# A change to a kernel

A Trainium2 kernel in raw Bass. Each change is traced through the code before it is run; then its result is given, and at the end why.

## The inputs

From the reference program:

~~~python
kernel_name = 'mk_xattn_ffn_d1_seqx_r8_e2d1ea'
~~~

The reference program's inputs, by name, type and shape:

~~~text
x: float32 [4, 256, 128]
ctx_768: float32 [4, 1601, 96]
L0_xattn_Wq: float32 [128, 512]
L0_xattn_Wk: float32 [96, 512]
L0_xattn_Wv: float32 [96, 512]
L0_xattn_Wo: float32 [512, 128]
L0_xattn_bo: float32 [128]
L0_ffn_router_w: float32 [128, 8]
L0_ffn_router_b: float32 [8]
L0_ffn_sw1: float32 [128, 256]
L0_ffn_sb1: float32 [256]
L0_ffn_sw2: float32 [256, 128]
L0_ffn_sb2: float32 [128]
L0_ffn_rw1: float32 [8, 128, 256]
L0_ffn_rb1: float32 [8, 256]
L0_ffn_rw2: float32 [8, 256, 128]
L0_ffn_rb2: float32 [8, 128]
~~~

## The kernel

This version passes the check below. Parts that the changes do not touch are left out, as marked.

~~~python
from contextlib import ExitStack
import concourse.bass as bass
from concourse import mybir
P = 128
WARM = 13
REST_0 = 8
REST_1 = 7
REST_2 = 6
TOP = 2
RING = 4
SCORE_BANKS = 3
LAG = 2
LEAD = 2.5
SLOTS = 7
ALU = mybir.AluOpType
ACT = mybir.ActivationFunctionType
F32 = mybir.dt.float32
F32R = mybir.dt.float32r
AX = mybir.AxisListType
LN_EPS = 1e-5
def key_units(chunks):
    return [list(range(c, min(c + 2, chunks))) for c in range(0, chunks, 2)]
PE_US = {"scores": 0.7, "v": 0.7, "values": 0.43, "max": 0.19, "g": 0.71, "shift": 0.44, "sums": 0.43, "y": 1.75,
         "yt": 0.22, "xt": 0.22, "xn": 0.5, "router": 1.35, "wrow": 0.44}
DVE_US = {"max": 0.51, "g": 1.45, "shift": 0.72, "y": 0.5, "yt": 1.4, "xt": 0.95,
          "xn": 1.5, "router": 0.5, "rank": 2.6, "wrow": 0.7, "stats": 1.0, "quotient": 1.2, "add": 1.2}
EXP_US, COPY_US, TILING_US, HOP_US, ADDED_US = 0.6, 0.6, 0.2, 0.08, 3.0
def plan(batches, pairs, chunks, heads_per_pair, tiles, blocks, halves, experts):
    units = key_units(chunks)
    n_units = len(units)
    order = [(b, p) for b in range(batches) for p in range(pairs)]
# ... lines 32 to 51 left out
            tasks.insert(8, ("m", 1))
            rest = [("v0", c) for c in range(n_v0, chunks)]
            tasks += rest[:2] + [("shift", b, p)] + rest[2:-2] + [("g",) + order[1]] + rest[-2:]
            start = len(tasks)
    last_max = {t[1:3]: n + 1 for n, t in enumerate(tasks) if t[0] == "max"}
    shifts = order[1:]
    behind = {(1, 2): [("ring", ("y",))], (3, 2): [("ring", ("yt",))], (5, 2): [("norm",)],
              (2, 3): [("ring", ("xt",))], (3, 3): [("ring", ("router",)), ("exp",)],
              (4, 3): [("rank",), ("best",)], (3, 6): [("ring", ("wrow",))]}
    main, held = [], []
    for n, (b, p) in enumerate(order):
        for u, unit in enumerate(units):
            for j, c in enumerate(unit):
# ... lines 65 to 76 left out
            for ago in (2, 3, 6):
                if n < ago:
                    continue
                qb, qp = order[n - ago]
                half = (qb + 1) * halves // batches - 1
                for x in behind.get((u, ago), []):
                    name = x[1][0] if x[0] == "ring" else x[0]
                    if qp == pairs - 1 and name in ("y", "yt", "xt"):
                        main.append(("ring", (name, qb)))
                    elif qp == pairs - 1 and name == "norm":
                        main.append((name, qb))
                    elif qp == pairs - 1 and (qb + 1) % (batches // halves) == 0:
                        main.append(("ring", (name, half)) if x[0] == "ring" else (name, half))
        main += held + [("sums", (b, p))] * (0 < n < len(order) - 1)
        held = []
    def event(task):
        return task if task[0] in ("v0", "stats", "normal", "m") else ("ring", task)
# ... lines 94 to 99 left out
    def ready(task):
        return max_end.get(task[1:3], 0.0) if task[0] == "shift" else 0.0
# ... lines 102 to 124 left out
    last, apart = None, 0
    v_at = [i for i, x in enumerate(main) if x[0] == "ring" and x[1][0] == "v"] + [len(main) + 9]
    for i, x in enumerate(main):
        kind, w = x
# ... lines 129 to 173 left out
        last = kind
    return out
def expert_order(half, experts):
    return [experts] + list(range(experts)) if half == 0 else list(range(experts)) + [experts]
def plan_experts(experts, chunks, halves, last_pair):
    b = last_pair[0]
    last = halves - 1
    per = (experts + 1) * chunks
    parts = [(None,)] * last + [(0, 1)]
    amid = {0: [("sums", last_pair), ("quotient", last_pair + (0,)), ("quotient", last_pair + (1,))], 2: [("ring", ("y", b))], 4: [("ring", ("xt", b))],
            5: [("ring", ("router", last)), ("exp", last)], 6: [("rank", last), ("best", last)], 8: [("ring", ("wrow", last))]}
    behind = {2: [("ring", ("yt", b))], 3: [("norm", b)]}
    out, n, waiting, weighted = [], 0, [], []
    for h in range(halves):
        for turn, e in enumerate(expert_order(h, experts)):
            new = list(range(n, n + chunks))
            out += [("first", i) for i in new]
            if e < experts:
                out.append(("ring", ("spread", h, e)))
            out += [("weigh", i) for i in new if e < experts]
            if h == 0:
                out += amid.get(turn, [])
            out += [("split", i) for i in weighted]
            weighted = new
            waiting.append(new)
            if len(waiting) > LAG:
                out += [("second", (i, part)) for i in waiting.pop(0) for part in parts[i // per]]
            if h and turn == LAG - 1:
                out.append(("out", (h - 1, None)))
            if h and turn == LAG:
                out.append(("ring", ("back", h - 1, None)))
            if h == 0:
                out += behind.get(turn, [])
            n += chunks
    out += [("split", i) for i in weighted]
    rest = [i for new in waiting for i in new]
    out += [("second", (i, 0)) for i in rest] + [("out", (last, 0))]
    out += [("second", (i, 1)) for i in rest[:-chunks]] + [("ring", ("back", last, 0))]
    out += [("second", (i, 1)) for i in rest[-chunks:]]
    return out + [("out", (last, 1)), ("ring", ("back", last, 1))]
def build(nc, x, ctxT, WqkT, Wv, Wo, bo, router_w, router_b, sw1, sb1, sw2, sb2, rw1, rb1, rw2, rb2, out):
    B, S, D = x.shape
    C, L = ctxT.shape[1:]
    INNER = Wv.shape[1]
    E, _, H = rw1.shape
    DH = 64
    HEADS = INNER // DH
    PAIRS = HEADS // 2
    T = S // P
    NT = B * T
    FULL = L // P
    REST = L - FULL * P
    CH = FULL + 1
    UNITS = key_units(CH)
    NU = len(UNITS)
    ROWC = C
    BLOCKS = 4
    BW = -(-L // BLOCKS)
    BW += BW % 2
    SCALE = float(DH) ** -0.5
    NE = E + 1
    HK = H // P
    HALF = 512
    NHALF = B * S // HALF
    TH = HALF // P
    WLO = 32
    assert D == P and 2 * DH == P and 0 < REST <= P and C + 1 <= P
    steps = plan(B, PAIRS, CH, 2, T, BLOCKS, NHALF, NE) + plan_experts(E, HK, NHALF, (B - 1, PAIRS - 1))
    ring_list = [w for kind, w in steps if kind == "ring"]
    ring_no = {w: k for k, w in enumerate(ring_list)}
    sorts = [[w for w in ring_list if w[0] == name] for name in ("v", "back")]
    sorts.append([w for w in ring_list if w[0] not in ("v", "back", "spread")])
    nth = {w: k for some in sorts for k, w in enumerate(some)}
    O_BANK = 7
# ... lines 248 to 250 left out
    for n, (kind, w) in enumerate(steps):
# ... lines 252 to 259 left out
    def quarter(i):
        return slice(i * BW, min((i + 1) * BW, L))
    def unit_no(b, p, u):
        return (b * PAIRS + p) * NU + u
    with ExitStack() as ctx:
        def sb(name, shape, dt=F32):
            return ctx.enter_context(nc.sbuf_tensor(name, shape, dt))
        def sem(name):
            return ctx.enter_context(nc.semaphore(name))
        ident = sb("ident", [P, P])
        x_sb = sb("x_sb", [P, NT, D])
        x1 = x_sb
        xn = sb("xn", [P, NT, D])
# ... lines 273 to 276 left out
        shift = sb("shift", [P, NT])
# ... lines 278 to 297 left out
        wo_sb = sb("wo_sb", [P, PAIRS, D])
# ... lines 299 to 301 left out
        wv_sb = probs[0:C, SLOTS - 1, 0, :]
        work = sb("work", [P, 2, 2 * PAIRS * S])
        psum_keys = work[:, 0, :].rearrange("p (a b c) -> p a b c", a=2, b=2)
        ones = sb("ones", [P, DH])
        rden = sb("rden", [P, S])
        oT = work[:, 1, :].rearrange("p (a b c) -> p a b c", a=2, b=PAIRS)
        yT = sb("yT", [P, S])
        bias_rows = sb("bias_rows", [NE * HK + 1, P])
        biasT = sb("biasT", [P, NE * HK + 1])
        w1_sb = work[:].rearrange("p a b -> p (a b)")[:, 0:NE * H].rearrange("p (e h) -> p e h", e=NE)
        w1_hi = sb("w1_hi", [D, NE, H], F32R)
        w1_lo = sb("w1_lo", [D, NE, H], F32R)
        w2_hi = sb("w2_hi", [P, NE, HK, D], F32R)
        w2_sb = raw[:].rearrange("p (e k d) -> p e k d", e=NE, k=HK)
        rw_sb = sb("rw_sb", [D, E])
        rw_hi = sb("rw_hi", [D, E], F32R)
        rw_lo = sb("rw_lo", [D, E], F32R)
        rb_sb = sb("rb_sb", [P, E])
        b2_rows = sb("b2_rows", [P, D])
        select = sb("select", [P, E], F32R)
        selectf = sb("selectf", [P, E])
        logit = sb("logit", [P, TH, E])
        neg_lmax = sb("neg_lmax", [P, TH])
        lexp = sb("lexp", [P, TH, E])
        lsum = sb("lsum", [P, TH])
        rsum = sb("rsum", [P, TH])
# ... lines 328 to 331 left out
        wrow = early[:].rearrange("p (t r) -> p t r", t=NT)
        wT = m_all[:].rearrange("d a h c -> d (a h c)")[:, 0:B * S]
        w_hi = sb("w_hi", [P, TH, E], F32R)
        outT = xn[:].rearrange("p t d -> p (t d)")
        out_sb = x_sb
        HID = (B * PAIRS * NU - NU) % SLOTS
        hid = probs[:, HID:HID + 2].rearrange("p a b c -> p (a b) c")
        HIDW = (HID + 2) % SLOTS
# ... lines 340 to 342 left out
        SPLITS = hid_hi.shape[1]
        def w2_lo(e):
            per = L // (HK * D)
            t = (ctxT_hi_all, ctxT_lo_all)[e // per]
            return t[:, B % 2, e % per * HK * D:(e % per + 1) * HK * D].rearrange("p (k d) -> p k d", k=HK)
        ps = ctx.enter_context(nc.psum_tensor("ps", [P, 8, 512], F32))
        def chunk_no(b, p, u, j):
            return (b * PAIRS + p) * CH + UNITS[u][j]
        def s_bank(n):
            return ps[:, n % SCORE_BANKS, :]
        def ring(k):
            return ps[:, ring_banks[k], :]
        o_bank = ps[:, O_BANK, 0:S]
        sums_bank = ps[:, O_BANK, S:2 * S]
        HB = 3
        def out_bank(h, part):
            return ps[:, 3, :] if part is None else ps[:, (O_BANK, 3)[part], 0:S]
        def tokens(h, part):
            return slice(h * HALF, (h + 1) * HALF) if part is None else slice(h * HALF + part * S, h * HALF + part * S + S)
# ... lines 362 to 364 left out
        wrow_zero = sem("wrow_zero")
        v_taken = sem("v_taken")
        s_ctx0, s_wqk1 = [sem(f"loaded_ctx0_{i}") for i in range(BLOCKS)], sem("loaded_wqk1")
        s_wqk, s_x0, s_x, s_wv = sem("loaded_wqk"), sem("loaded_x0"), sem("loaded_x"), sem("loaded_wv")
        s_ctx = [sem(f"loaded_ctx{b}") for b in range(B)]
        s_wo, s_bias, s_w1, s_w2 = sem("loaded_wo"), sem("loaded_bias"), sem("loaded_w1"), sem("loaded_w2")
        s_rw, s_b2 = sem("loaded_router"), sem("loaded_b2")
        pool_done = sem("pool_done")
        consts_ready = sem("consts_ready")
        w_split = sem("w_split")
        rstd_ready = sem("rstd_ready")
        var_ready = sem("var_ready")
        dve_done = sem("dve_done")
        setup_filled = sem("setup_filled")
        setup_taken = sem("setup_taken")
        xn0_ready, xn_ready = sem("xn0_ready"), sem("xn_ready")
        s_bias_turned = sem("bias_turned")
        ring_filled = sem("ring_filled")
        ring_taken = sem("ring_taken")
        sums_filled, sums_taken = sem("sums_filled"), sem("sums_taken")
# ... lines 385 to 388 left out
        summed = sem("summed")
# ... lines 390 to 398 left out
        def sums_done(b, p):
            return sums_taken, 2 * (b * PAIRS + p) + 2
        def taken(w):
            if w[0] == "v":
                return v_taken, nth[w] + 1
            if w[0] == "back":
                return out_ready, nth[w] + 1
            if w[0] == "spread":
                return hidw_ready, weighed[items.index((w[1], w[2], HK - 1))]
            return ring_taken, nth[w] + 1
        def activations(n):
            return hid[:, n % 4, :] if items[n][1] == E else hid_w[:, n % 8, :]
        def m_parts(i):
            bank, n = ((0, 1), (2, PAIRS - 1))[i]
            hi, lo = (m.rearrange("p (a two) c -> p two a c", two=2)[:, :, i:i + n, :] for m in (m_hi, m_lo))
            return hi, lo, ps[:, bank:bank + 2, 0:n * C].rearrange("p two (a c) -> p two a c", a=n)
        block = ctx.enter_context(nc.Block())
        items = [(h, e, k) for h in range(NHALF) for e in expert_order(h, E) for k in range(HK)]
        NI = len(items)
        LAST_LO = NI - 2 * HK
# ... lines 419 to 422 left out
        LAST_UNIT = B * PAIRS * NU
        LAST_PAIR = (B - 1, PAIRS - 1)
        HID_UNITS = LAST_UNIT - NU + 2
        HID_SUMS = (B * PAIRS - 1) * (NU - 1) + HID_UNITS - (LAST_UNIT - NU) - 1
        assert HID + 2 <= SLOTS and HIDW + 4 <= SLOTS and (HID_UNITS - 1) % SLOTS == HID + 1
        def adds(pair, u):
            if pair == 0:
                return "pool"
            return "dve" if u == NU - 1 or pair >= B * PAIRS - 2 or pair == B * PAIRS - 3 and u >= 4 else "pool"
        def add_probabilities(ops, engine, then_own, w):
            b, p, u, _ = w
            n, pair = unit_no(b, p, u), b * PAIRS + p
# ... lines 435 to 440 left out
            if u == 1:
                if pair >= 2:
                    engine.wait_ge(sums_filled, pair - 1)
                ops.tensor_tensor(acc, probs[:, (n - 1) % SLOTS], pr, ALU.add).then_inc(summed, 1)
            elif u < NU - 1:
                ops.tensor_tensor(acc, acc, pr, ALU.add).then_inc(summed, 1)
            else:
                then_own(ops.tensor_tensor(acc[:, 0], acc[:, 0], acc[:, 1], ALU.add))
                ops.tensor_tensor(acc[0:REST, 0], acc[0:REST, 0], pr[0:REST, 0], ALU.add).then_inc(summed, 1)
        @block.sync
        def _(sp):
            xv = x_sb[:].rearrange("p (b j) d -> p b (j d)", j=T)
            xd = x.rearrange("b (p j) d -> p b (j d)", j=T)
            def load_ctx(b):
                if b:
                    sp.wait_ge(ctx_lo_ready, BLOCKS * b)
                for i in range(1 if b else BLOCKS):
                    cs = slice(0, L) if b else quarter(i)
                    sp.dma_start(ctx_raw[:, cs], ctxT[b][:, cs]).then_inc(s_ctx[b] if b else s_ctx0[i], 16)
            sp.dma_start(xv[:, 0:1], xd[:, 0:1]).then_inc(s_x0, 16)
            sp.dma_start(early[:, 0:P + C], WqkT[:, 0:P + C]).then_inc(s_wqk, 16)
            load_ctx(0)
            sp.dma_start(wv_sb, Wv).then_inc(s_wv, 16)
            sp.dma_start(early[:, P + C:PAIRS * (P + C)], WqkT[:, P + C:PAIRS * (P + C)]).then_inc(s_wqk1, 16)
            sp.dma_start(xv[:, 1:B], xd[:, 1:B]).then_inc(s_x, 16)
            sp.dma_start(w1_sb[:, 0:E], rw1.rearrange("e d h -> d e h")).then_inc(s_w1, 16)
            sp.dma_start(w1_sb[:, E], sw1).then_inc(s_w1, 16)
            sp.dma_start(rw_sb[:], router_w).then_inc(s_rw, 16)
            sp.dma_start(rb_sb[:], router_b.rearrange("(o e) -> o e", o=1).to_broadcast([P, E])).then_inc(s_rw, 16)
            sp.dma_start(bias_rows[0:E * HK], rb1.rearrange("e (k p) -> (e k) p", p=P)).then_inc(s_bias, 16)
            sp.dma_start(bias_rows[E * HK:NE * HK], sb1.rearrange("(k p) -> k p", p=P)).then_inc(s_bias, 16)
            sp.dma_start(bias_rows[NE * HK:NE * HK + 1], bo.rearrange("(k p) -> k p", p=P)).then_inc(s_bias, 16)
            sp.dma_start(wo_sb[:], Wo.rearrange("(c p) d -> p c d", p=P)).then_inc(s_wo, 16)
            load_ctx(1)
            sp.wait_ge(pool_done, 4)
            sp.dma_start(b2_rows[0:E], rb2).then_inc(s_b2, 16)
            sp.dma_start(b2_rows[WLO:WLO + E], rb2).then_inc(s_b2, 16)
            sp.dma_start(b2_rows[E:E + 1], sb2.rearrange("(o d) -> o d", o=1)).then_inc(s_b2, 16)
            for b in range(2, B):
                load_ctx(b)
            sp.wait_ge(ctx_lo_ready, BLOCKS * B)
            sp.dma_start(w2_sb[:, 0:E], rw2.rearrange("e (k p) d -> p e k d", p=P)).then_inc(s_w2, 16)
            sp.dma_start(w2_sb[:, E], sw2.rearrange("(k p) d -> p k d", p=P)).then_inc(s_w2, 16)
            n = 0
            for kind, w in steps:
                if kind == "ring" and w[0] == "back":
                    n += 1
                    sp.wait_ge(out_ready, n)
                    t = tokens(*w[1:])
                    b0, b1 = t.start // S, t.stop // S
                    sp.dma_start(out[b0:b1].rearrange("b (p j) d -> p b (j d)", j=T),
                                 out_sb[:, b0 * T:b1 * T, :].rearrange("p (b j) d -> p b (j d)", j=T)
                                 ).then_inc(s_out, 16)
            sp.wait_ge(s_out, 16 * n)
        @block.gpsimd
        def _(pool):
            g = nc.gpsimd
            done = [0]
            def own(ins):
                done[0] += 1
                ins.then_inc(pool_done, 1)
            def then_own(ins):
                own(ins)
                pool.wait_ge(pool_done, done[0])
            def inverse_roots(tiles, round_no):
                pool.wait_ge(var_ready, round_no)
                if round_no == 1:
                    g.tensor_tensor(rstd[:, tiles], veps[:, tiles], neg_half[:, tiles], ALU.pow).then_inc(rstd_ready, 1)
                    return
                then_own(g.tensor_scalar(veps[:, tiles], mv[:, tiles, 1], LN_EPS, None, ALU.add))
                then_own(g.tensor_tensor(rstd[:, tiles], veps[:, tiles], neg_half[:, tiles], ALU.pow))
                then_own(g.tensor_tensor(shift[:, tiles], mv[:, tiles, 0], rstd[:, tiles], ALU.mult))
                g.tensor_scalar(shift[:, tiles], shift[:, tiles], -1.0, None, ALU.mult).then_inc(rstd_ready, 1)
            own(g.memset(ones[:], 1.0))
            own(g.memset(neg_half[:], -0.5))
# ... lines 516 to 521 left out
            def low_part(b, i):
                pool.wait_ge(ctx_hi_ready, BLOCKS * b + i + 1)
                cs = quarter(i)
                g.tensor_tensor(ctxT_lo[:, b % 2, cs], ctx_raw[:, cs], ctxT_hi[0:C, b % 2, cs].bitcast(F32),
                                ALU.subtract).then_inc(ctx_lo_ready, 1)
            low_part(0, 0)
            pool.wait_ge(s_wv, 16)
            pool.wait_ge(wv_hi_ready, 1)
            g.tensor_tensor(wv_lo[:], wv_sb, wv_hi[:].bitcast(F32), ALU.subtract).then_inc(w_split, 1)
            for i in range(1, BLOCKS):
                low_part(0, i)
            g.memset(ctxT_hi[C:C + 1, :, :].bitcast(F32), 1.0).then_inc(consts_ready, 1)
            pool.wait_ge(consts_ready, 2)
            then_own(g.memset(selectf[:], 0.0))
            for base in (0, -WLO):
# ... lines 537 to 539 left out
            g.memset(rprob[:], -1.0).then_inc(consts_ready, 1)
            pool.wait_ge(s_w1, 32)
            pool.wait_ge(s_rw, 32)
            own(g.tensor_copy(w1_hi[:], w1_sb))
            then_own(g.tensor_copy(rw_hi[:], rw_sb[:]))
            g.tensor_tensor(w1_lo[:], w1_sb, w1_hi[:].bitcast(F32), ALU.subtract).then_inc(w_split, 1)
            g.tensor_tensor(rw_lo[:], rw_sb[:], rw_hi[:].bitcast(F32), ALU.subtract).then_inc(w_split, 1)
            pool.wait_ge(setup_filled, 3)
            g.memset(wrow, 0.0).then_inc(wrow_zero, 1)
            pool.wait_ge(wrow_zero, 1)
            g.memset(wrow[:, :, E:E + 1], 1.0).then_inc(wrow_zero, 1)
            pool.wait_ge(w_split, 3)
            pool.wait_ge(wrow_zero, 2)
            for kind, w in steps:
                if kind == "ctx":
                    low_part(*w)
                if kind == "best" and w < NHALF - 1:
                    pool.wait_ge(ranked, w + 1)
                    then_own(g.tensor_tensor(weight[:], rprob[:, :, 0:E], low[:, :, 0:E], ALU.subtract))
                    then_own(g.tensor_copy(w_hi[:], weight[:]))
                    hi = w_hi[:].bitcast(F32)
                    wr = wrow[:, w * TH:(w + 1) * TH, :]
                    g.tensor_copy(wr[:, :, 0:E], hi)
                    g.tensor_tensor(wr[:, :, WLO:WLO + E], weight[:], hi, ALU.subtract).then_inc(w_ready, 1)
                if kind == "w2":
                    pool.wait_ge(w2_hi_ready, w + 1)
                    g.tensor_tensor(w2_lo(w), w2_sb[:, w], w2_hi[:, w].bitcast(F32), ALU.subtract
                                    ).then_inc(w2_split, 1)
                if kind == "stats":
                    inverse_roots(slice(w * T, w * T + T), w + 1)
                if kind == "ring" and w[0] == "yt":
                    inverse_roots(slice(w[1] * T, w[1] * T + T), B + w[1] + 1)
                if kind == "split":
                    if w >= LAST_LO:
                        continue
                    pool.wait_ge(hid_hi_ready, w + 1)
                    if w >= SPLITS:
                        pool.wait_ge(w2_done, w - SPLITS + 1)
                    g.tensor_tensor(hid_lo[:, w % SPLITS, :], activations(w), hid_hi[:, w % SPLITS, :].bitcast(F32),
                                    ALU.subtract).then_inc(hid_lo_ready, 1)
                if kind == "scores" and w[3] == 0 and adds(w[0] * PAIRS + w[1], w[2]) == "pool":
                    add_probabilities(g, pool, then_own, w)
        @block.scalar
        def _(act):
            def high_part(b, i):
                act.wait_ge(s_ctx[b] if b else s_ctx0[i], 16)
                if b >= 2:
                    act.wait_ge(scores_ready, chunk_no(b - 1, 0, 0, 0))
                cs = quarter(i)
                nc.scalar.copy(ctxT_hi[0:C, b % 2, cs], ctx_raw[:, cs]).then_inc(ctx_hi_ready, 1)
            def normal(src, tiles, round_no):
                act.wait_ge(rstd_ready, round_no)
                for t in tiles:
                    ins = nc.scalar.activation(xn[:, t, :], src[:, t, :], ACT.Identity, bias=shift[:, t:t + 1],
                                               scale=rstd[:, t:t + 1])
                ins.then_inc(xn_ready, 1)
            act.wait_ge(setup_filled, 1)
            hi, _, src = m_parts(0)
            nc.scalar.copy(hi, src).then_inc(first_ready, 1)
            act.wait_ge(setup_filled, 2)
            nc.scalar.copy(xnT_hi[:, 0:S], ps[:, 7, 0:S]).then_inc(first_ready, 1)
# ... lines 601 to 605 left out
            for kind, w in steps:
                if kind == "m":
                    act.wait_ge(setup_filled, 3)
                    hi, _, src = m_parts(1)
                    nc.scalar.copy(hi, src).then_inc(first_ready, 1)
                elif kind == "ctx":
                    high_part(*w)
                elif kind == "normal":
                    normal(x_sb, range(w * T, w * T + T), w + 1)
                elif kind == "norm":
                    if w == 0:
                        act.wait_ge(*taken(("xn", 1)))
                    normal(x1, range(w * T, (w + 1) * T), B + w + 1)
                elif kind == "ring" and w[0] == "v":
# ... lines 620 to 681 left out
        def _(dve):
            v = nc.vector
            count = [0]
            def then_own(ins):
                count[0] += 1
                ins.then_inc(dve_done, 1)
                dve.wait_ge(dve_done, count[0])
            def halves(hi, lo, src, signal):
                then_own(v.tensor_copy(hi, src))
                v.tensor_tensor(lo, src, hi.bitcast(F32), ALU.subtract).then_inc(signal, 1)
            def moments(src, tiles):
                for t in tiles:
                    ins = v.bn_stats(stats[:, t, :], src[:, t, :])
                then_own(ins)
                for t in tiles:
                    ins = v.bn_aggr(mv[:, t, :], stats[:, t, :])
                return ins
            def quotient(b, p, i):
                pair, q = b * PAIRS + p, slice(i * P, i * P + P)
                dve.wait_ge(sums_filled, pair + 1)
                v.reciprocal(rden[:, q], sums_bank[:, q]).then_inc(rden_ready, 1)
                dve.wait_ge(rden_ready, 2 * pair + i + 1)
                v.tensor_tensor(oT[:, b % 2, p, q], o_bank[:, q], rden[:, q], ALU.mult).then_inc(sums_taken, 1)
            dve.wait_ge(s_x0, 16)
            then_own(moments(x_sb, range(T)))
            v.tensor_scalar(veps[:, 0:T], mv[:, 0:T, 1], LN_EPS, None, ALU.add).then_inc(var_ready, 1)
            dve.wait_ge(rstd_ready, 1)
            for t in range(T):
# ... lines 710 to 713 left out
            hi, lo, src = m_parts(0)
            v.tensor_tensor(lo, src, hi.bitcast(F32), ALU.subtract).then_inc(setup_taken, 1)
            dve.wait_ge(first_ready, 2)
            v.tensor_tensor(xnT_lo[:, 0:S], ps[:, 7, 0:S], xnT_hi[:, 0:S].bitcast(F32), ALU.subtract
                            ).then_inc(setup_taken, 1)
            for kind, w in steps:
                if kind == "m":
                    dve.wait_ge(first_ready, 3)
                    hi, lo, src = m_parts(1)
                    v.tensor_tensor(lo, src, hi.bitcast(F32), ALU.subtract).then_inc(setup_taken, 1)
                if kind == "scores" and w[3] == 1 and adds(w[0] * PAIRS + w[1], w[2]) == "dve":
                    add_probabilities(v, dve, then_own, w)
# ... lines 726 to 729 left out
                if kind == "ring" and w[0] != "v":
                    k = ring_no[w]
                    src = ring(k)
                    dve.wait_ge(ring_filled, k + 1)
                    b = w[1]
                    if w[0] == "xn":
                        t0 = T + 4 * b
                        t1 = min(t0 + 4, NT)
                        if b == 1:
                            v.tensor_copy(biasT[:], src[:, P * (t1 - t0):P * (t1 - t0) + NE * HK + 1]
                                          ).then_inc(s_bias_turned, 1)
                        halves(xnT_hi[:, t0 * P:t1 * P], xnT_lo[:, t0 * P:t1 * P], src[:, 0:(t1 - t0) * P], ring_taken)
                    elif w[0] == "g":
                        hs = slice(2 * w[2], 2 * w[2] + 2)
                        gv = src[0:C, :].rearrange("p (h s) -> p h s", h=2)
                        hi = g_hi[0:C, b % 2, hs, :]
                        v.tensor_copy(hi, gv).then_inc(g_hi_ready, 1)
                        dve.wait_ge(g_hi_ready, b * PAIRS + w[2] + 1)
                        v.tensor_tensor(g_lo[:, b % 2, hs, :], gv, hi.bitcast(F32), ALU.subtract
                                        ).then_inc(ring_taken, 1)
                    elif w[0] == "max":
                        _, b, p, i, t, blk = w
                        v.tensor_reduce(maxes[:, p % 2, i * T + t, blk:blk + 1], src[:, 0:BW], AX.X,
                                        ALU.max).then_inc(ring_taken, 1)
                        if (i, t, blk) == (1, T - 1, BLOCKS - 1):
                            dve.wait_ge(*taken(w))
                            v.tensor_reduce(neg_max[:, p % 2, :, C], maxes[:, p % 2, :, :], AX.X, ALU.max,
                                            negate=True).then_inc(max_ready, 1)
                    elif w[0] == "shift":
                        p = w[2]
                        v.tensor_copy(g_hi[C:C + 1, b % 2, 2 * p:2 * p + 2, :],
                                      src[C:C + 1, :].rearrange("p (h s) -> p h s", h=2)).then_inc(ring_taken, 1)
                    elif w[0] == "y":
                        v.tensor_scalar(yT[:], src[:, 0:S], biasT[:, NE * HK:NE * HK + 1], None,
                                        ALU.add).then_inc(ring_taken, 1)
                    elif w[0] == "yt":
                        tiles = range(b * T, (b + 1) * T)
                        v.tensor_tensor(x1[:, b * T:(b + 1) * T, :], src[:, 0:T * D].rearrange("p (t d) -> p t d", t=T),
                                        x_sb[:, b * T:(b + 1) * T, :], ALU.add).then_inc(ring_taken, 1)
                        dve.wait_ge(*taken(w))
                        moments(x1, tiles).then_inc(var_ready, 1)
                    elif w[0] == "xt":
                        halves(xnT_hi[:, b * S:(b + 1) * S], xnT_lo[:, b * S:(b + 1) * S], src[:, 0:S], ring_taken)
                    elif w[0] == "router":
                        if b == 0:
                            dve.wait_ge(s_rw, 32)
                        v.tensor_tensor(logit[:], src[:, 0:TH * E].rearrange("p (t e) -> p t e", e=E),
                                        rb_sb[:].unsqueeze(1).to_broadcast([P, TH, E]), ALU.add).then_inc(ring_taken, 1)
                        dve.wait_ge(*taken(w))
                        ins = v.tensor_reduce(neg_lmax[:], logit[:], AX.X, ALU.max, negate=True)
                        if b < NHALF - 1:
# ... lines 781 to 785 left out
                    elif w[0] == "back":
                        t = tokens(*w[1:])
                        t0, t1 = t.start // P, t.stop // P
                        v.tensor_tensor(out_sb[:, t0:t1, :], src[:, 0:(t1 - t0) * P].rearrange("p (t d) -> p t d", d=D),
                                        x1[:, t0:t1, :], ALU.add).then_inc(out_ready, 1)
                    elif w[0] == "wrow":
                        v.tensor_copy(wT[:, b * HALF:(b + 1) * HALF], src).then_inc(ring_taken, 1)
                elif kind == "rank":
                    dve.wait_ge(lexp_ready, w + 1)
# ... lines 795 to 809 left out
                elif kind == "best" and w == NHALF - 1:
                    dve.wait_ge(ranked, w + 1)
                    dve.wait_ge(wrow_zero, 2)
                    then_own(v.tensor_tensor(weight[:], rprob[:, :, 0:E], low[:, :, 0:E], ALU.subtract))
                    then_own(v.tensor_copy(w_hi[:], weight[:]))
                    hi = w_hi[:].bitcast(F32)
                    wr = wrow[:, w * TH:(w + 1) * TH, :]
                    v.tensor_copy(wr[:, :, 0:E], hi)
                    v.tensor_tensor(wr[:, :, WLO:WLO + E], weight[:], hi, ALU.subtract).then_inc(w_ready, 1)
                elif kind == "stats":
                    dve.wait_ge(s_x, 16)
                    moments(x_sb, range(w * T, w * T + T)).then_inc(var_ready, 1)
                elif kind == "weigh":
                    n, (h, e, k) = w, items[w]
# ... lines 824 to 849 left out
        def _(pe):
            mm, turn = nc.tensor.matmul, nc.tensor.transpose
            idr = ident[:]
            def three(dst, a_hi, a_lo, b_hi, b_lo, start=True, stop=True):
                mm(dst, a_hi, b_hi, start=start, stop=False)
                mm(dst, a_hi, b_lo, start=False, stop=False)
                return mm(dst, a_lo, b_hi, start=False, stop=stop)
            def keep_awake(n):
                for _ in range(n):
                    mm(ps[0:DH, 4, 0:DH], ones[:], ones[:], start=True, stop=True)
            pe.wait_ge(pool_done, 1)
            keep_awake(WARM)
            def product_of_weights(i):
                for p in ((0,), range(1, PAIRS))[i]:
                    for r in range(2):
                        rows, j = slice(DH * r, DH * r + DH), p - i
                        ins = mm(ps[:, 2 * i + r, j * C:(j + 1) * C], wqT[rows, p, :], wkT[rows, p, :],
                                 start=True, stop=True)
                ins.then_inc(setup_filled, 1)
# ... lines 869 to 877 left out
            def ring_free(k):
                if ring_last[k] is not None:
                    pe.wait_ge(*taken(ring_list[ring_last[k]]))
            def row_sums(b, p):
                pair = b * PAIRS + p
                pe.wait_ge(summed, (pair + 1) * (NU - 1))
                for i in range(2):
                    ins = mm(sums_bank[DH * i:DH * (i + 1), :], ones[:, :],
                             psum_keys[:, pair % 2, 0, i * S:(i + 1) * S], start=True, stop=True)
                ins.then_inc(sums_filled, 1)
            for kind, w in steps:
                if kind == "sums":
                    row_sums(*w)
                if kind == "ring":
# ... lines 892 to 895 left out
                    if w[0] == "xn":
                        pe.wait_ge(xn_ready, 2 + b)
                        t0 = T + 4 * b
                        t1 = min(t0 + 4, NT)
                        for t in range(t0, t1):
                            ins = turn(dst[:, (t - t0) * P:(t - t0 + 1) * P], xn[:, t, :], idr)
                        if b == 1:
                            pe.wait_ge(s_bias, 48)
                            nb = NE * HK + 1
                            ins = turn(dst[:, (t1 - t0) * P:(t1 - t0) * P + nb], bias_rows[:, :], idr[0:nb, 0:nb])
                    elif w[0] == "g":
                        if b == 0:
                            pe.wait_ge(setup_taken, 3 if w[2] else 2)
                        if b and w[2] == 0:
                            pe.wait_ge(*taken(("xn", 1)))
                        for i in range(2):
                            h = 2 * w[2] + i
# ... lines 913 to 930 left out
                        pe.wait_ge(max_ready, b * PAIRS + p + 1)
                        for j in range(2 * T):
                            ins = turn(dst[0:C + 1, j * P:(j + 1) * P], neg_max[:, p % 2, j, :], idr)
                    elif w[0] == "y":
                        pe.wait_ge(*sums_done(b, PAIRS - 1))
                        pe.wait_ge(s_wo, 16)
                        for c in range(PAIRS):
                            ins = mm(dst[:, 0:S], wo_sb[:, c, :], oT[:, b % 2, c, :], start=(c == 0),
                                     stop=(c == PAIRS - 1))
                    elif w[0] == "yt":
                        pe.wait_ge(*taken(("y", b)))
                        for t in range(T):
                            ins = turn(dst[:, t * D:(t + 1) * D], yT[:, t * P:(t + 1) * P], idr)
                    elif w[0] == "xt":
                        pe.wait_ge(xn_ready, B + b)
                        for t in range(T):
                            ins = turn(dst[:, t * P:(t + 1) * P], xn[:, b * T + t, :], idr)
                    elif w[0] == "router":
                        pe.wait_ge(w_split, 3)
                        pe.wait_ge(*taken(("xt", (b + 1) * B // NHALF - 1)))
                        for t in range(TH):
                            q = slice((b * TH + t) * P, (b * TH + t + 1) * P)
# ... lines 953 to 963 left out
                    elif w[0] == "spread":
                        h, e = w[1:]
                        pe.wait_ge(*taken(("wrow", h)))
                        ins = mm(dst, select[:, e:e + 1].to_broadcast([P, P]), wT[:, h * HALF:(h + 1) * HALF],
                                 start=True, stop=True)
# ... lines 969 to 975 left out
                elif kind == "scores":
# ... lines 977 to 982 left out
                    if j == 0:
                        if u == 0 and p == 0:
                            pe.wait_ge(ctx_lo_ready, BLOCKS * (b + 1))
                        pe.wait_ge(*taken(("shift", b, p)))
                    if n >= SCORE_BANKS:
                        pe.wait_ge(probs_ready, n - SCORE_BANKS + 1)
# ... lines 989 to 997 left out
                elif kind == "values":
# ... lines 999 to 1005 left out
                    if p == 0 and b:
                        pe.wait_ge(*taken(("v", b, c)))
                    for i in range(2):
                        h = 2 * p + i
# ... lines 1010 to 1013 left out
                elif kind == "v0":
                    c = w
                    rows = P if c < FULL else REST
                    pe.wait_ge(ctx_lo_ready, (c * P + rows - 1) // BW + 1)
                    if c == 0:
                        pe.wait_ge(w_split, 1)
# ... lines 1020 to 1025 left out
                elif kind == "first":
# ... lines 1027 to 1030 left out
                    if n >= HB:
                        pe.wait_ge(hid_ready, n - HB + 1)
                    pe.wait_ge(*taken(("xt", (h + 1) * B // NHALF - 1)))
                    q = slice(h * HALF, (h + 1) * HALF)
                    ks = slice(k * P, (k + 1) * P)
                    three(ps[:, n % HB, :], w1_hi[:, e, ks], w1_lo[:, e, ks], xnT_hi[:, q], xnT_lo[:, q]
                          ).then_inc(h_ready, 1)
                elif kind == "second":
                    n, part = w
                    h, e, k = items[n]
                    per = NI // NHALF
                    acc, q = out_bank(h, part), tokens(h, part)
                    if n % per == 0:
                        pe.wait_ge(*sums_done(*LAST_PAIR))
                        pe.wait_ge(s_b2, 48)
                        pe.wait_ge(w2_split, NE)
                        pe.wait_ge(*taken(ring_list[LAST_OF_3]))
                        if h:
                            pe.wait_ge(outT_taken, h)
                        pe.wait_ge(*taken(("wrow", h)))
                        mm(acc, b2_rows[:], wT[:, q].bitcast(F32), start=True, stop=False)
                    pe.wait_ge(hid_lo_ready, n + 1)
                    cols = slice(q.start - h * HALF, q.stop - h * HALF)
                    ins = three(acc, w2_hi[:, e, k, :], w2_lo(e)[:, k, :], hid_hi[:, n % SPLITS, cols],
                                hid_lo[:, n % SPLITS, cols], start=False, stop=(n % per == per - 1))
                    if part != 0:
                        ins.then_inc(w2_done, 1)
                    elif n == NI - 1:
                        ins.then_inc(acc_done, 1)
_INS = ["x", "ctx_T", "WqkT", "L0_xattn_Wv", "L0_xattn_Wo", "L0_xattn_bo",
        "L0_ffn_router_w", "L0_ffn_router_b", "L0_ffn_sw1", "L0_ffn_sb1", "L0_ffn_sw2", "L0_ffn_sb2",
        "L0_ffn_rw1", "L0_ffn_rb1", "L0_ffn_rw2", "L0_ffn_rb2"]
def kernel(**inputs):
# ... lines 1064 to 1074 left out
    for name in _INS:
        a = _np.ascontiguousarray(given[name])
        arrays[f"in_{name}_dram"] = a
        args.append(nc.dram_tensor(f"in_{name}_dram", a.shape, _mybir.dt.from_np(a.dtype), kind="ExternalInput").ap())
    shape = inputs["x"].shape
    out = nc.dram_tensor("out_0_dram", shape, _mybir.dt.from_np(_np.dtype("float32")), kind="ExternalOutput").ap()
# ... lines 1081 to 1084 left out
~~~

## The check

Each version is built for the chip and then run in the instruction-level simulator with its race detector on. The run must end, and the outputs must be finite and agree with the reference within bounds. A version can fail by a data race, a semaphore race, a deadlock, NaN or inf, wrong values, a read of memory that it has not written, or a refusal by the build. The simulator fills memory that was never written with NaN and refuses most reads of bytes that still belong to an earlier tile. The race detector takes semaphore waits and drains, with what follows from them, as order. Queue order serves between TensorE's matmuls and transposes, except in the row-tile case below; on another engine it does not order a compute instruction's write after an earlier compute instruction's read, whatever the distance. It also counts as data races, when nothing orders them, two engines on one PSUM bank and 32-partition quadrant, reads included; two matmuls from different row tiles of one tiling mode into one bank and quadrant; and two Pool instructions in which different Q7 cores both read or both write the same 16 partitions, the cores being counted from each operand's start partition. A wait on an engine's compute instruction covers its earlier compute instructions. Most reads of SBUF or PSUM bytes last written under another tensor's name are refused, padding included.

## Change 1, to the kernel above

~~~diff
--- before.py
+++ after.py
@@ -20,9 +20,9 @@
 LN_EPS = 1e-5
 def key_units(chunks):
     return [list(range(c, min(c + 2, chunks))) for c in range(0, chunks, 2)]
-PE_US = {"scores": 0.7, "v": 0.7, "values": 0.43, "max": 0.19, "g": 0.71, "shift": 0.44, "sums": 0.43, "y": 1.75,
-         "yt": 0.22, "xt": 0.22, "xn": 0.5, "router": 1.35, "wrow": 0.44}
-DVE_US = {"max": 0.51, "g": 1.45, "shift": 0.72, "y": 0.5, "yt": 1.4, "xt": 0.95,
+PE_US = {"scores": 0.7, "v": 0.7, "values": 0.43, "max": 0.19, "g": 0.71, "shift": 0.44, "sums": 0.43, "y": 1.9,
+         "xt": 0.22, "xn": 0.5, "router": 1.35, "wrow": 0.44}
+DVE_US = {"max": 0.51, "g": 1.45, "shift": 0.72, "y": 1.4, "xt": 0.95,
           "xn": 1.5, "router": 0.5, "rank": 2.6, "wrow": 0.7, "stats": 1.0, "quotient": 1.2, "add": 1.2}
 EXP_US, COPY_US, TILING_US, HOP_US, ADDED_US = 0.6, 0.6, 0.2, 0.08, 3.0
 def plan(batches, pairs, chunks, heads_per_pair, tiles, blocks, halves, experts):
@@ -55,7 +55,7 @@
             start = len(tasks)
     last_max = {t[1:3]: n + 1 for n, t in enumerate(tasks) if t[0] == "max"}
     shifts = order[1:]
-    behind = {(1, 2): [("ring", ("y",))], (3, 2): [("ring", ("yt",))], (5, 2): [("norm",)],
+    behind = {(2, 2): [("ring", ("y",))], (5, 2): [("norm",)],
               (2, 3): [("ring", ("xt",))], (3, 3): [("ring", ("router",)), ("exp",)],
               (4, 3): [("rank",), ("best",)], (3, 6): [("ring", ("wrow",))]}
     main, held = [], []
@@ -81,7 +81,7 @@
                 half = (qb + 1) * halves // batches - 1
                 for x in behind.get((u, ago), []):
                     name = x[1][0] if x[0] == "ring" else x[0]
-                    if qp == pairs - 1 and name in ("y", "yt", "xt"):
+                    if qp == pairs - 1 and name in ("y", "xt"):
                         main.append(("ring", (name, qb)))
                     elif qp == pairs - 1 and name == "norm":
                         main.append((name, qb))
@@ -181,8 +181,8 @@
     per = (experts + 1) * chunks
     parts = [(None,)] * last + [(0, 1)]
     amid = {0: [("sums", last_pair), ("quotient", last_pair + (0,)), ("quotient", last_pair + (1,))], 2: [("ring", ("y", b))], 4: [("ring", ("xt", b))],
-            5: [("ring", ("router", last)), ("exp", last)], 6: [("rank", last), ("best", last)], 8: [("ring", ("wrow", last))]}
-    behind = {2: [("ring", ("yt", b))], 3: [("norm", b)]}
+            5: [("ring", ("router", last)), ("exp", last)], 6: [("rank", last)], 7: [("best", last)], 8: [("ring", ("wrow", last))]}
+    behind = {3: [("norm", b)]}
     out, n, waiting, weighted = [], 0, [], []
     for h in range(halves):
         for turn, e in enumerate(expert_order(h, experts)):
@@ -236,7 +236,7 @@
     HALF = 512
     NHALF = B * S // HALF
     TH = HALF // P
-    WLO = 32
+    WLO, W3 = 32, 64
     assert D == P and 2 * DH == P and 0 < REST <= P and C + 1 <= P
     steps = plan(B, PAIRS, CH, 2, T, BLOCKS, NHALF, NE) + plan_experts(E, HK, NHALF, (B - 1, PAIRS - 1))
     ring_list = [w for kind, w in steps if kind == "ring"]
@@ -305,9 +305,9 @@
         ones = sb("ones", [P, DH])
         rden = sb("rden", [P, S])
         oT = work[:, 1, :].rearrange("p (a b c) -> p a b c", a=2, b=PAIRS)
-        yT = sb("yT", [P, S])
-        bias_rows = sb("bias_rows", [NE * HK + 1, P])
-        biasT = sb("biasT", [P, NE * HK + 1])
+        bo_sb = sb("bo_sb", [P, D])
+        bias_rows = sb("bias_rows", [NE * HK, P])
+        biasT = sb("biasT", [P, NE * HK])
         w1_sb = work[:].rearrange("p a b -> p (a b)")[:, 0:NE * H].rearrange("p (e h) -> p e h", e=NE)
         w1_hi = sb("w1_hi", [D, NE, H], F32R)
         w1_lo = sb("w1_lo", [D, NE, H], F32R)
@@ -318,6 +318,7 @@
         rw_lo = sb("rw_lo", [D, E], F32R)
         rb_sb = sb("rb_sb", [P, E])
         b2_rows = sb("b2_rows", [P, D])
+        b2_parts = sb("b2_parts", [P, D], F32R)
         select = sb("select", [P, E], F32R)
         selectf = sb("selectf", [P, E])
         logit = sb("logit", [P, TH, E])
@@ -368,7 +369,8 @@
         s_wqk, s_x0, s_x, s_wv = sem("loaded_wqk"), sem("loaded_x0"), sem("loaded_x"), sem("loaded_wv")
         s_ctx = [sem(f"loaded_ctx{b}") for b in range(B)]
         s_wo, s_bias, s_w1, s_w2 = sem("loaded_wo"), sem("loaded_bias"), sem("loaded_w1"), sem("loaded_w2")
-        s_rw, s_b2 = sem("loaded_router"), sem("loaded_b2")
+        s_rw, s_b2, s_bo = sem("loaded_router"), sem("loaded_b2"), sem("loaded_bo")
+        bo_added, b2_split = sem("bo_added"), sem("b2_split")
         pool_done = sem("pool_done")
         consts_ready = sem("consts_ready")
         w_split = sem("w_split")
@@ -406,6 +408,10 @@
             if w[0] == "spread":
                 return hidw_ready, weighed[items.index((w[1], w[2], HK - 1))]
             return ring_taken, nth[w] + 1
+        def twice(rows):
+            return rows.rearrange("p t (a r) -> p t a r", r=W3)
+        def high_weights(rows):
+            return (twice(rows)[:, :, :, 0:E], w_hi[:].bitcast(F32).unsqueeze(2).to_broadcast([P, TH, P // W3, E]))
         def activations(n):
             return hid[:, n % 4, :] if items[n][1] == E else hid_w[:, n % 8, :]
         def m_parts(i):
@@ -469,13 +475,15 @@
             sp.dma_start(rb_sb[:], router_b.rearrange("(o e) -> o e", o=1).to_broadcast([P, E])).then_inc(s_rw, 16)
             sp.dma_start(bias_rows[0:E * HK], rb1.rearrange("e (k p) -> (e k) p", p=P)).then_inc(s_bias, 16)
             sp.dma_start(bias_rows[E * HK:NE * HK], sb1.rearrange("(k p) -> k p", p=P)).then_inc(s_bias, 16)
-            sp.dma_start(bias_rows[NE * HK:NE * HK + 1], bo.rearrange("(k p) -> k p", p=P)).then_inc(s_bias, 16)
+            sp.dma_start(bo_sb[:], bo.rearrange("(o d) -> o d", o=1).to_broadcast([P, D])).then_inc(s_bo, 16)
             sp.dma_start(wo_sb[:], Wo.rearrange("(c p) d -> p c d", p=P)).then_inc(s_wo, 16)
             load_ctx(1)
             sp.wait_ge(pool_done, 4)
             sp.dma_start(b2_rows[0:E], rb2).then_inc(s_b2, 16)
             sp.dma_start(b2_rows[WLO:WLO + E], rb2).then_inc(s_b2, 16)
-            sp.dma_start(b2_rows[E:E + 1], sb2.rearrange("(o d) -> o d", o=1)).then_inc(s_b2, 16)
+            sp.dma_start(b2_rows[W3:W3 + E], rb2).then_inc(s_b2, 16)
+            for r in (0, W3):
+                sp.dma_start(b2_rows[r + E:r + E + 1], sb2.rearrange("(o d) -> o d", o=1)).then_inc(s_b2, 16)
             for b in range(2, B):
                 load_ctx(b)
             sp.wait_ge(ctx_lo_ready, BLOCKS * B)
@@ -547,7 +555,7 @@
             pool.wait_ge(setup_filled, 3)
             g.memset(wrow, 0.0).then_inc(wrow_zero, 1)
             pool.wait_ge(wrow_zero, 1)
-            g.memset(wrow[:, :, E:E + 1], 1.0).then_inc(wrow_zero, 1)
+            g.memset(twice(wrow)[:, :, :, E], 1.0).then_inc(wrow_zero, 1)
             pool.wait_ge(w_split, 3)
             pool.wait_ge(wrow_zero, 2)
             for kind, w in steps:
@@ -559,15 +567,26 @@
                     then_own(g.tensor_copy(w_hi[:], weight[:]))
                     hi = w_hi[:].bitcast(F32)
                     wr = wrow[:, w * TH:(w + 1) * TH, :]
-                    g.tensor_copy(wr[:, :, 0:E], hi)
+                    g.tensor_copy(*high_weights(wr))
                     g.tensor_tensor(wr[:, :, WLO:WLO + E], weight[:], hi, ALU.subtract).then_inc(w_ready, 1)
+                if kind == "scores" and w == (1, 0, 0, 0):
+                    pool.wait_ge(xn_ready, B - 1)
+                    pool.wait_ge(s_bo, 16)
+                    g.tensor_tensor(x_sb[:], x_sb[:], bo_sb[:].unsqueeze(1).to_broadcast([P, NT, D]), ALU.add
+                                    ).then_inc(bo_added, 1)
+                if kind == "scores" and w == (2, 1, 0, 0):
+                    pool.wait_ge(s_b2, 80)
+                    then_own(g.tensor_copy(b2_parts[:], b2_rows[:]))
+                    low_rows = b2_parts[W3:P, :]
+                    g.tensor_tensor(low_rows, b2_rows[W3:P, :], low_rows.bitcast(F32), ALU.subtract
+                                    ).then_inc(b2_split, 1)
                 if kind == "w2":
                     pool.wait_ge(w2_hi_ready, w + 1)
                     g.tensor_tensor(w2_lo(w), w2_sb[:, w], w2_hi[:, w].bitcast(F32), ALU.subtract
                                     ).then_inc(w2_split, 1)
                 if kind == "stats":
                     inverse_roots(slice(w * T, w * T + T), w + 1)
-                if kind == "ring" and w[0] == "yt":
+                if kind == "ring" and w[0] == "y":
                     inverse_roots(slice(w[1] * T, w[1] * T + T), B + w[1] + 1)
                 if kind == "split":
                     if w >= LAST_LO:
@@ -736,7 +755,7 @@
                         t0 = T + 4 * b
                         t1 = min(t0 + 4, NT)
                         if b == 1:
-                            v.tensor_copy(biasT[:], src[:, P * (t1 - t0):P * (t1 - t0) + NE * HK + 1]
+                            v.tensor_copy(biasT[:], src[:, P * (t1 - t0):P * (t1 - t0) + NE * HK]
                                           ).then_inc(s_bias_turned, 1)
                         halves(xnT_hi[:, t0 * P:t1 * P], xnT_lo[:, t0 * P:t1 * P], src[:, 0:(t1 - t0) * P], ring_taken)
                     elif w[0] == "g":
@@ -760,9 +779,7 @@
                         v.tensor_copy(g_hi[C:C + 1, b % 2, 2 * p:2 * p + 2, :],
                                       src[C:C + 1, :].rearrange("p (h s) -> p h s", h=2)).then_inc(ring_taken, 1)
                     elif w[0] == "y":
-                        v.tensor_scalar(yT[:], src[:, 0:S], biasT[:, NE * HK:NE * HK + 1], None,
-                                        ALU.add).then_inc(ring_taken, 1)
-                    elif w[0] == "yt":
+                        dve.wait_ge(bo_added, 1)
                         tiles = range(b * T, (b + 1) * T)
                         v.tensor_tensor(x1[:, b * T:(b + 1) * T, :], src[:, 0:T * D].rearrange("p (t d) -> p t d", t=T),
                                         x_sb[:, b * T:(b + 1) * T, :], ALU.add).then_inc(ring_taken, 1)
@@ -814,7 +831,7 @@
                     then_own(v.tensor_copy(w_hi[:], weight[:]))
                     hi = w_hi[:].bitcast(F32)
                     wr = wrow[:, w * TH:(w + 1) * TH, :]
-                    v.tensor_copy(wr[:, :, 0:E], hi)
+                    v.tensor_copy(*high_weights(wr))
                     v.tensor_tensor(wr[:, :, WLO:WLO + E], weight[:], hi, ALU.subtract).then_inc(w_ready, 1)
                 elif kind == "stats":
                     dve.wait_ge(s_x, 16)
@@ -900,8 +917,8 @@
                         for t in range(t0, t1):
                             ins = turn(dst[:, (t - t0) * P:(t - t0 + 1) * P], xn[:, t, :], idr)
                         if b == 1:
-                            pe.wait_ge(s_bias, 48)
-                            nb = NE * HK + 1
+                            pe.wait_ge(s_bias, 32)
+                            nb = NE * HK
                             ins = turn(dst[:, (t1 - t0) * P:(t1 - t0) * P + nb], bias_rows[:, :], idr[0:nb, 0:nb])
                     elif w[0] == "g":
                         if b == 0:
@@ -934,13 +951,10 @@
                     elif w[0] == "y":
                         pe.wait_ge(*sums_done(b, PAIRS - 1))
                         pe.wait_ge(s_wo, 16)
-                        for c in range(PAIRS):
-                            ins = mm(dst[:, 0:S], wo_sb[:, c, :], oT[:, b % 2, c, :], start=(c == 0),
-                                     stop=(c == PAIRS - 1))
-                    elif w[0] == "yt":
-                        pe.wait_ge(*taken(("y", b)))
                         for t in range(T):
-                            ins = turn(dst[:, t * D:(t + 1) * D], yT[:, t * P:(t + 1) * P], idr)
+                            for c in range(PAIRS):
+                                ins = mm(dst[:, t * D:(t + 1) * D], oT[:, b % 2, c, t * P:(t + 1) * P], wo_sb[:, c, :],
+                                         start=(c == 0), stop=(c == PAIRS - 1))
                     elif w[0] == "xt":
                         pe.wait_ge(xn_ready, B + b)
                         for t in range(T):
@@ -1042,13 +1056,13 @@
                     acc, q = out_bank(h, part), tokens(h, part)
                     if n % per == 0:
                         pe.wait_ge(*sums_done(*LAST_PAIR))
-                        pe.wait_ge(s_b2, 48)
+                        pe.wait_ge(b2_split, 1)
                         pe.wait_ge(w2_split, NE)
                         pe.wait_ge(*taken(ring_list[LAST_OF_3]))
                         if h:
                             pe.wait_ge(outT_taken, h)
                         pe.wait_ge(*taken(("wrow", h)))
-                        mm(acc, b2_rows[:], wT[:, q].bitcast(F32), start=True, stop=False)
+                        mm(acc, b2_parts[:], wT[:, q], start=True, stop=False)
                     pe.wait_ge(hid_lo_ready, n + 1)
                     cols = slice(q.start - h * HALF, q.stop - h * HALF)
                     ins = three(acc, w2_hi[:, e, k, :], w2_lo(e)[:, k, :], hid_hi[:, n % SPLITS, cols],
~~~

### Trace

1. The hunks, in order.
- Cost tables: `yt` is dropped and `y` is re-priced. This affects the order from `plan` only.
- `plan`: `y` moves from (1,2) to (2,2), and the `yt` ring entry goes.
- `plan_experts`: `best` moves to turn 7, and `yt` goes.
- `W3 = 64`.
- `yT` is replaced by `bo_sb [P, D]`. `bias_rows` and `biasT` lose one row or column. `b2_parts` is new (F32R).
- New semaphores: `s_bo`, `bo_added`, `b2_split`.
- New helpers `twice` and `high_weights`: views of `wrow` and `w_hi`.
- SP: `bo` is broadcast into `bo_sb`, `s_bias` has two DMAs, `s_b2` has five.
- Pool: ones go into two columns of `wrow`, high weights are copied twice, `x_sb += bo`, `b2_parts` is split, and `inverse_roots` is keyed on `y`.
- DVE: narrower `biasT` copy, `y` does the residual add after `bo_added`, `best` copies twice.
- PE: `s_bias` 32, `y` computed token-major, and the bias matmul uses `b2_parts` after `b2_split`.

2. Sizes. `xn` waits `xn_ready, 2 + b` for tiles from `T + 4*b`, and `xt` waits `B + b`. This fits B=4, T=2, S=256, NT=8. ScalarE `normal` counts 1..3 for batches 1..3, and `norm` b gives 4+b. Then NHALF=2 and TH=4. Turns up to 8 fit E=8.

3. Can the Pool add on `x_sb` overtake an earlier reader?
- ScalarE reads batches 1..3 in `normal`. `pool.wait_ge(xn_ready, B - 1)` is 3, which is the last of them.
- DVE reads batch 0 at set-up and batches 1..3 in `stats`. Each `stats` increments `var_ready`, and Pool waits for value 4 in `inverse_roots` before ScalarE's third `normal` can run. That wait covers DVE's earlier instructions.
- The loads `s_x0` and `s_x` are waited on by DVE ahead of those moments.
- Increments 4 and above of `xn_ready` need `norm`, which follows `y`, which follows `bo_added`. Only the third `normal` can meet the wait.
- Output and first input cover the same partitions from 0, so each Q7 core keeps its own. `s_bo` 16 is the single DMA.

4. Can that wait block for ever? The scores of batch 1 need its `g`, whose PE step waits `taken(("xn", 1))`, which needs `xn_ready` 3. So Pool's `stats` steps must lie before `scores (1,0,0,0)`. The `bo` DMA is issued before `load_ctx(1)`, with no wait in front of it. `y(0)` stands two pairs behind the last pair of batch 0, after that scores step, so `dve.wait_ge(bo_added, 1)` is met.

5. The `y` matmul. `oT[:, b%2, c, t*P:(t+1)*P]` is stationary [128,128] and `wo_sb[:, c, :]` is moving, both F32. The result is [token, d] in columns `t*128`. At t=0, c=0 starts and the rest accumulate. At t=1, `start` clears the bank's bits again. The Trainium skill, "PSUM — Partial Sum Buffer", states that this clears bits and not data, and warns only about two groups open at once. Group 0 is finished by then and matmuls run in program order, so columns 0:128 survive. DVE reads `src[:, 0:T*D]` = 0:256, all of it written. The layout equals that of the old `yt` transposes, and x + bo + y is the same sum.

6. Is `oT` overwritten too early now that `y` comes one unit later? The next writer of `oT[:, b%2]` is the quotient of batch b+2, which waits `sums_filled` on a later PE instruction. That wait covers `y(b)`.

7. Waits that leave with `yt`. PE's `taken(("y", b))` guarded `yT`, which is gone. DVE keeps `dve.wait_ge(*taken(w))` before `moments`. `var_ready` reaches 4 after set-up and the three `stats`, and `y(b)` makes it 5+b, which equals `B + w[1] + 1`. `nth` and `ring_no` are rebuilt from `steps`. The lines forming `ring_banks`, `ring_last` and `LAST_OF_3`, and the scheduler in `plan`, are left out.

8. Pool now stops at `y(3)` in turn 2, before the splits of turn 1's items. Ahead of `y` on PE stand `first` and `spread` of turn 2. Their printed waits are `hid_ready`, `taken(xt)`, `taken(wrow)` and `ring_free`. The first `second` comes after those splits. No printed wait ahead of `y` asks for `hid_lo_ready` of turn 1, so no cycle shows.

9. `s_bias`: two DMAs give 32, matching `pe.wait_ge(s_bias, 32)`. The transpose writes `nb = NE*HK` columns after column 256, and DVE copies exactly those.

10. `s_b2`: three `rb2` loads and two `sb2` loads give 80, and only the full count is waited on. The destination rows 0:8, 32:40, 64:72, 8 and 72 are disjoint. They follow `pool_done` 4 and precede `load_ctx(2)`, so Pool's wait at `scores (2,1,0,0)` depends on nothing later. The old matmul read `b2_rows[:]` whole, so the other rows are written under that name.

11. Q7 cores on `b2_parts`. The copy starts at partition 0, so cores 4..7 write partitions 64..127. The subtraction starts at 64, so cores 0..3 touch those partitions. The Trainium skill, "GPSIMD Engine Reference", warns that consecutive Pool instructions are no barrier between cores. `then_own(g.tensor_copy(b2_parts[:], b2_rows[:]))` puts a semaphore wait between the two, which orders them. All three operands of the subtraction are SBUF from partition 64. The `done` counter is shared with the later waits and stays consistent, and SP's `pool_done, 4` refers to earlier increments.

12. Values of the bias matmul. `wT` has P rows, so a `wrow` row has 128 columns and `twice` gives a=2.

| Rows of `wT` / `b2_parts` | `wT` | `b2_parts` |
|---|---|---|
| 0:8 | w_hi | hi(b2) |
| 8 | 1 | hi(sb2) |
| 32:40 | w_lo | hi(b2) |
| 64:72 | w_hi | lo(b2) |
| 72 | 1 | lo(sb2) |

The sum lacks only lo·lo, the term that `three` also drops. `wT` is already used without a bitcast beside the F32R `select`, so both operands are F32R. PE reads `b2_parts` after `b2_split` 1.

13. Does `spread` count the new rows 64:72? `selectf` is zeroed and then set for `base in (0, -WLO)`, that is for two offsets, and neither is 64. The body of that loop is left out. The printed offsets select rows e and 32+e.

14. `high_weights`: output and input are both [P, 4, 2, 8], three free dims, with a repeated source only. Columns 0:8 and 64:72 miss 32:40 and the ones at 8 and 72. The memset of ones stays behind `wrow_zero` 1, and `w_ready` on the following instruction covers the copy. `best` in turn 7 still waits `ranked` and precedes `wrow` in turn 8.

15. Space: `yT` frees 1024 bytes per partition, and `bo_sb` and `b2_parts` take 512 each, so there is no growth. Three more semaphores fit among the 256 on the core, of which some are reserved.

16. No printed line gives a fault. The riskiest new access is the in-place Pool add over all of `x_sb`, closed by `pool.wait_ge(xn_ready, B - 1)` before it and `dve.wait_ge(bo_added, 1)` after it. The next is the partition-64 subtraction, closed by `then_own`. The remaining doubt is the re-planned ring banks in the lines left out. The version should pass.

Verdict before the run: it passes the check (chance of passing: 76 in 100).

### Result

The version failed with a data race.

~~~text
RaceCondition: Serialization hazard (Pool instruction with Q7 core 0 reading SBUF partitions 64-79 then Pool instruction with Q7 core 4 reading SBUF partitions 64-79): the earlier instruction is Pool instruction #103 and engine Pool is only synchronized with Pool instructions through #102 when the current instruction issues; two Q7 cores both reading, or both writing, the same 16 SBUF partitions at the same time can corrupt data and hang the Pool engine (seen on trn2 hardware). Make the Pool engine wait for the earlier instruction's completion before it issues the current one.
Earlier instruction:
I-344 :  PL TensorTensor wait:S[pool_done]>=24 out=[dt.float32r@b2_parts_set+8192:[[128, 64], [1, 128]]] in=[dt.float32@b2_rows_set+8192:[[128, 64], [1, 128]], dt.float32@b2_parts_set+8192:[[128, 64], [1, 128]]] op=AluOpType.subtract  update:S[b2_split]++1
Current instruction:
I-348 :  PL TensorTensor wait:S[sums_filled]>=8 out=[dt.float32@work_set+1024:[[4096, 128], [1, 1024]]] in=[dt.float32@probs_set:[[7168, 128], [1, 1024]], dt.float32@probs_set+1024:[[7168, 128], [1, 1024]]] op=AluOpType.add  update:S[summed]++1
~~~

## Trying a fix

The message pairs two Pool instructions. The earlier, #103, updates `b2_split`: it is the subtraction over `b2_parts[W3:P, :]`, whose cores count from partition 64, so core 0 reads 64-79. The current one starts at partition 0, so core 4 reads 64-79. It is the u == 1 add of pair 9 (`work` rows of 4096 give PAIRS = 4), waiting `sums_filled` for pair - 1 = 8. That TensorE count says nothing of the subtraction, and the `then_own` copy before it covers Pool only through #102. Step 11 checked that side alone; the new `low_rows` subtraction has no wait behind it. A repair must make Pool wait for its completion before any next Pool instruction. A wait directly behind it on its own `b2_split` covers every successor and leaves `pool_done` unchanged. No other new printed Pool compute instruction starts off partition 0.

~~~diff
--- before.py
+++ after.py
@@ -581,4 +581,5 @@
                     g.tensor_tensor(low_rows, b2_rows[W3:P, :], low_rows.bitcast(F32), ALU.subtract
                                     ).then_inc(b2_split, 1)
+                    pool.wait_ge(b2_split, 1)
                 if kind == "w2":
                     pool.wait_ge(w2_hi_ready, w + 1)
~~~

The copy in front is already waited for, and now the subtraction completes before Pool issues anything that counts its cores from partition 0. The new wait needs only that subtraction, which has been issued, so it cannot deadlock. `b2_split` rises once, and TensorE's wait for 1 stays valid; no space is added. What remains is a fault later in the run, in the doubled weight rows or the re-planned banks left out. That risk is moderate. Chance of passing: 87 in 100.

The patched version passed the check.

The passing run confirms that Pool's own wait on `b2_split` closes the reported pair, and it shows no further fault; the patched version was not run on a chip. The patch cures the fault with a real completion wait. It gives up any overlap between the `low_rows` subtraction and Pool's next instruction. The try's "before any next Pool instruction" asks for more than the rule: the wait need only stand ahead of the next Pool instruction in which a different Q7 core reads partitions that the subtraction reads, or writes partitions that it writes.

## Why change 1 failed

The rule comes from the check's description and from the message: Q7 cores are counted from each operand's start partition, and two unordered Pool instructions may not have different cores both reading, or both writing, the same 16 partitions. The buffers may differ; the conflict is over partitions. Before the change no partition-64 subtraction stood at this point. The older memset on `ctxT_hi[C:C + 1, :, :]` is followed by `pool.wait_ge(consts_ready, 2)`. The message reports corruption and hangs on trn2.

The trace in hindsight. Step 11 went wrong. It found the shifted mapping ("The subtraction starts at 64, so cores 0..3 touch those partitions") but weighed it only against the copy into the same tensor. Step 16 repeated this with "closed by `then_own`", so its "No printed line gives a fault" was false.

The printed code showed the gap. The subtraction ends in `.then_inc(b2_split, 1)`, and the only wait on `b2_split` was PE's, in `second`. For `b` = 2, `p` = 1, `adds` returns "pool" at `u == 1`, so a 128-partition add from partition 0 follows later in Pool's queue. Looking at what comes after the subtraction, and not only at what comes before it, would have found the fault.

The semaphore counts of steps 9 and 10 hold, and the patched version passed with no second fault.

To carry over. When a change adds or moves a Pool instruction, compare the start partitions of its operands with those of the Pool instructions before and after it that no wait or drain orders against it: where different Q7 cores, counted from the start partitions, would both read or both write the same 16 partitions, this check wants a Pool wait or drain that covers the earlier one's completion between the two, even where the other instruction touches other buffers. An increment that only another engine waits on does not supply that order, unless Pool then waits on something that follows that engine's wait.
